# A change to a kernel

A Trainium2 kernel in raw Bass. Each change is traced through the code before it is run; then its result is given, and at the end why.

## The inputs

From the reference program:

~~~python
kernel_name = 'mk_seq_preln_d2_jaxref_r8_2521b6'
~~~

The reference program's inputs, by name, type and shape:

~~~text
L0_attn_x: float32 [2, 1024, 128]
L0_attn_w_qkv: float32 [384, 128]
L0_attn_w_proj: float32 [128, 128]
L0_attn_b_proj: float32 [128]
L0_attn_w_dwc: float32 [128, 3]
L0_attn_b_dwc: float32 [128]
L0_ffn_router_w: float32 [8, 128]
L0_ffn_w1: float32 [8, 128, 512]
L0_ffn_w2: float32 [8, 512, 128]
L1_attn_Wa: float32 [128, 128]
L1_attn_Wx: float32 [128, 128]
L1_attn_ba: float32 [128]
L1_attn_bx: float32 [128]
L1_attn_Lam: float32 [128]
L1_ffn_router_scale: float32 [128]
L1_ffn_router_w: float32 [128, 8]
L1_ffn_gating_w: float32 [8, 2, 256, 128]
L1_ffn_linear_w: float32 [8, 256, 128]
L1_ffn_per_expert_scale: float32 [8]
~~~

## The kernel

This version passes the check below. Parts that the changes do not touch are left out, as marked.

~~~python
import concourse.bass as bass
from concourse import mybir
from contextlib import ExitStack
BATCH, SEQ, CH = 2, 1024, 128
TOKENS = BATCH * SEQ
P = 128
TILES = TOKENS // P
TG = 4
GROUPS = TILES // TG
GT = TG * P
HEADS = 16
HD = CH // HEADS
FOCUS_EPS = 1e-6
LN_EPS = 1e-5
RMS_EPS = 1e-6
EXPERTS, TOP = 8, 2
HID0, HID1 = 512, 256
SLOT_TILES = TOKENS * TOP // P + EXPERTS - 1
# ... lines 19 to 24 left out
CHUNK = 1024
# ... lines 26 to 31 left out
def two_layers(nc, x, wqkv, wproj, cols, rows, wpack, wa, wx, out, upto=99):
    f32, f32r, i32, u32 = mybir.dt.float32, mybir.dt.float32r, mybir.dt.int32, mybir.dt.uint32
    ALU, ACT, AX = mybir.AluOpType, mybir.ActivationFunctionType, mybir.AxisListType
# ... lines 35 to 40 left out
    with ctx:
        def sb(name, shape, dt=f32):
            return ctx.enter_context(nc.sbuf_tensor(name, shape, dt))
        def sem(name):
            return ctx.enter_context(nc.semaphore(name))
        X = sb("X", [P, TILES, CH])
        XN = sb("XN", [P, TILES, CH])
        XNT = sb("XNT", [P, GROUPS, GT])
        BQ = sb("BQ", [P, 2, GROUPS, GT])
        O = sb("O", [P, BATCH, SEQ + 2])
# ... lines 51 to 57 stand in the diff
        WP = sb("WP", [P, CH])
        WK = sb("WK", [P, 3, CH])
        WA = sb("WA", [P, CH])
        WX = sb("WX", [P, CH])
        COLS = sb("COLS", [P, C_END])
        ROWS = sb("ROWS", [1, CH + EXPERTS])
        BIAS = sb("BIAS", [P, CH + EXPERTS])
        BD = sb("BD", [P, P])
        IDENT = sb("IDENT", [P, P])
        UPPER = sb("UPPER", [P, P])
        ONES = sb("ONES", [P, P])
        HEADM = sb("HEADM", [P, P])
        NEGHALF = sb("NEGHALF", [P, TG])
        PAD = sb("PAD", [P, XW])
        IOTA8 = sb("IOTA8", [P, EXPERTS])
# ... lines 73 to 83 stand in the diff
        RSTD = sb("RSTD", [P, 5, TILES])
        ALAM = sb("ALAM", [P, 1])
        RSC = sb("RSC", [P, EXPERTS])
# ... lines 87 to 105 left out
        xnt = XNT[:, :, :].rearrange("p g n -> p (g n)")
        xn = XN[:, :, :].rearrange("p t c -> p (t c)")
# ... lines 108 to 112 left out
        H = [xn[:, i * HID0:(i + 1) * HID0] for i in range(3)]
        G0 = [xnt[:, 512 + i * HID1:512 + (i + 1) * HID1] for i in range(3)]
        HH = [sb(f"HH{i}", [P, HID0], f32r) for i in range(3)]
        HL = [sb(f"HL{i}", [P, HID0], f32r) for i in range(3)]
# ... lines 117 to 122 stand in the diff
                at += low * UP_COLS
                return W[:, at:at + CHUNK]
            pairs = W[:, 2 * at:2 * (at + CHUNK)].rearrange("p (n two c) -> p n two c", two=2, c=CH)
            return pairs[:, :, low, :]
        def chunk(c):
            at = (c if c < CHUNKS0 else c - CHUNKS0) * CHUNK
            raw = RAW[:, c % 2, :]
# ... lines 130 to 137 stand in the diff
        for n in """stats aggr ve rstd norm xs0 xs1 xs2 xt xh xl h1 gel h ht hh hl y ys yo0 yo1 yo2
              meta sent yrow ylo ysfree""".split():
            s[n] = sem("s_" + n)
# ... lines 141 to 147 left out
        def sp_ffn(sp, l):
            B, RB = l * SLOT_TILES, l * 16 * (SLOT_TILES // 3)
            sp.wait_ge(s[f"padrow_{l}"], 1)
            for e in range(EXPERTS):
                r = sp.value_load(CNTI[0:1, l, 0, e:e + 1], min_val=e * REG, max_val=e * REG + TOKENS)
                sp.dma_start(slots_d[l][bass.ds(r, P), :], PAD[:, :]).then_inc(s[f"pads_{l}"], 16)
# ... lines 154 to 156 left out
            def load(j, i, u):
# ... lines 158 to 161 left out
                sp.dma_start(XS[u][:, :], slots_d[l][bass.ds(r, P), :]).then_inc(s[f"xs{u}"], 16)
            for u in range(3):
                load(slice(u, u + 1), None, u)
            with sp.Fori(1, SLOT_TILES // 3) as i:
                for u in range(3):
                    load(bass.ds(i * 3 + u, 1), i, u)
# ... lines 168 to 176 left out
        def _(sp):
            for g in range(GROUPS):
                sp.dma_start(X[:, g * TG:(g + 1) * TG, :], x_v[:, g * TG:(g + 1) * TG, :]
                             ).then_inc(s[f"x{g}"], 16)
                if g == 0:
                    sp.dma_start(WQKV[:, :], wqkv).then_inc(s["wqkv"], 16)
# ... lines 183 to 190 left out
            sp.wait_ge(s["const"], 11)
# ... lines 192 to 204 left out
            done = {1: "x1a", 2: "x1a", 3: "res_0", 4: "xc"}.get(upto, "res_1")
            for g in range(GROUPS):
                sp.wait_ge(s[done], g + 1)
# ... lines 208 to 250 left out
        def pool_combine(pool, l):
            for g in range(GROUPS):
                pool.wait_ge(s[f"yl{g}_{l}"], 16 * TOP)
                nc.gpsimd.tensor_tensor(Q[:, g], Q[:, g], K[:, g], ALU.add).then_inc(s[f"sum_{l}"], 1)
        @block.gpsimd
        def _(pool):
            g_ = nc.gpsimd
            c = [0]
            def const(ins, wait=True):
                c[0] += 1
                ins.then_inc(s["const"], 1)
                if wait:
                    pool.wait_ge(s["const"], c[0])
            const(g_.memset(NEGHALF[:, :], -0.5), False)
            const(g_.memset(ONES[:, :], 1.0), False)
            const(g_.memset(IDENT[:, :], 0.0), False)
            const(g_.memset(UPPER[:, :], 1.0), False)
            const(g_.memset(HEADM[:, :], 1.0), False)
            const(g_.memset(PAD[:, :], 0.0))
            const(g_.affine_select(out=IDENT[:, :], in_=IDENT[:, :], compare_op=ALU.not_equal, fill=1.0,
                                   base=0, pattern=[[-1, P]], channel_multiplier=1), False)
            const(g_.affine_select(out=UPPER[:, :], in_=UPPER[:, :], compare_op=ALU.is_gt, fill=0.0,
                                   base=0, pattern=[[1, P]], channel_multiplier=-1), False)
            hm = HEADM[:, :].rearrange("p (h d) -> p h d", d=HD)
            const(g_.affine_select(out=hm, in_=hm, compare_op=ALU.is_ge, fill=0.0,
                                   base=0, pattern=[[-HD, HEADS], [0, HD]], channel_multiplier=1))
            const(g_.affine_select(out=hm, in_=hm, compare_op=ALU.is_ge, fill=0.0,
                                   base=HD - 1, pattern=[[HD, HEADS], [0, HD]], channel_multiplier=-1), False)
            const(g_.memset(PAD[:, CH:CH + 1].bitcast(i32), NO_ROW), False)
            for l in range(2):
                const(g_.memset(MC[:, l, 0, :], 0.0), False)
# ... lines 282 to 289 stand in the diff
                          allow_small_or_imprecise_dtypes=True), False)
            const(g_.iota(JIDX[:, :], pattern=[[1, SLOT_TILES]], base=0, channel_multiplier=0,
                          allow_small_or_imprecise_dtypes=True))
            assert c[0] == NC_TOTAL, c[0]
# ... lines 294 to 296 left out
            def low(n, end=CHUNKS0):
                for _ in range(n):
                    k = wl[0]
                    if k >= end:
                        return
                    wl[0] += 1
# ... lines 303 to 326 stand in the diff
                g_.iota(PB[:, :, :, CH:CH + 1].rearrange("p k t a -> p k (t a)").bitcast(i32),
                        pattern=[[TOKENS, TOP], [P, TILES]], base=0, channel_multiplier=1).then_inc(s["dest"], 1)
# ... lines 329 to 338 left out
            if upto >= 4:
                pool.wait_ge(s["y"], SLOT_TILES)
                low(CHUNKS, CHUNKS)
                for g in range(GROUPS):
                    pool_rstd(pool, 2, g)
                for g in range(GROUPS):
                    pool.wait_ge(s["i"], g + 1)
                    g_.tensor_tensor(K[:, g], K[:, g], XNT[:, g], ALU.mult).then_inc(s["ix"], 1)
# ... lines 347 to 355 left out
        def act_copy(act, dst, src, sm):
            nc.scalar.activation(dst, src, ACT.Copy).then_inc(s[sm], 1)
        def act_route(act, l, g):
            act.wait_ge(s[f"nT_ps_{l}"], g + 1)
            act_copy(act, XNT[:, g], bank[g % 2][:, :], f"nT_{l}")
            if l == 1:
                for t in range(g * TG, (g + 1) * TG):
                    act.wait_ge(s["norm"], 3 * TILES + t + 1)
# ... lines 364 to 371 left out
        def act_ffn(act, l):
            B, RB = l * SLOT_TILES, l * 16 * (SLOT_TILES // 3)
            F = HID0 if l == 0 else HID1
            def first(u, n):
                act.wait_ge(s["xt"], B + n)
                act_copy(act, XH[u][:, :], bank[0][:, 0:P], "xh")
            def gelu(u, n, old):
                act.wait_ge(s["h1"], B + n)
                if old is not None:
                    act.wait_ge(s["ht"] if l == 0 else s["h"], old)
                if l == 0:
                    nc.scalar.activation(H[u][:, :], bank[1 + u][:, :], ACT.Gelu).then_inc(s["gel"], 1)
                else:
                    nc.scalar.activation(G0[u][:, :], bank[1 + u][:, 0:F], ACT.Gelu_apprx_tanh
                                         ).then_inc(s["gel"], 1)
            def high(u, n, old):
                act.wait_ge(s["ht"], B + n)
                if old is not None:
                    act.wait_ge(s["y"], B + old)
                act_copy(act, HH[u][:, 0:F], bank[4 + u][:, 0:F], "hh")
# ... lines 392 to 396 left out
                                     ).then_inc(s["ylo"], 1)
            def tile(j):
# ... lines 399 to 420 stand in the diff
            weigh_low(1, tile(last + 1), last + 2)
            weigh_low(2, tile(last + 2), last + 3)
        @block.scalar
        def _(act):
            a_ = nc.scalar
            act.dma_start(COLS[:, :], cols).then_inc(s["small"], 16)
            act.dma_start(ROWS[:, :], rows).then_inc(s["small"], 16)
            act.dma_start(WP[:, :], wproj).then_inc(s["wproj"], 16)
# ... lines 429 to 431 left out
            def high(n, end=CHUNKS0):
                for _ in range(n):
                    k = wh[0]
                    if k >= end:
                        return
                    wh[0] += 1
                    act.wait_ge(s[f"wraw{k % 2}"], 16 * (k // 2 + 1))
# ... lines 439 to 469 stand in the diff
                    act_route(act, 0, g)
                    if g >= 1:
# ... lines 472 to 475 left out
            if upto >= 4:
                act.wait_ge(s["y"], SLOT_TILES)
                high(CHUNKS, CHUNKS)
                act.wait_ge(s["small"], 32)
                a_.activation(ALAM[:, :], COLS[:, C_LAM:C_LAM + 1], ACT.Sigmoid).then_inc(s["alam"], 1)
                for g in range(GROUPS):
                    act.wait_ge(s["t3_ps"], g + 1)
                    act_copy(act, XNT[:, g], bank[g % 2][:, :], "t3")
# ... lines 484 to 486 left out
                    a_.activation(Q[:, g], bank[2 + g % 2][:, :], ACT.Sigmoid,
                                  bias=COLS[:, C_BA:C_BA + 1]).then_inc(s["r"], 1)
                    act.wait_ge(s["i_ps"], g + 1)
                    a_.activation(K[:, g], bank[4 + g % 2][:, :], ACT.Sigmoid,
                                  bias=COLS[:, C_BX:C_BX + 1]).then_inc(s["i"], 1)
                act.wait_ge(s["alam"], 1)
                for g in range(GROUPS):
                    act.wait_ge(s["r"], g + 1)
                    a_.activation(Q[:, g], Q[:, g], ACT.Exp, scale=-float(np.log(8.0))).then_inc(s["e"], 1)
                for g in range(GROUPS):
                    act.wait_ge(s["at"], g + 1)
                    act.wait_ge(s["t3_ps"], GROUPS)
                    a_.activation(XN[:, g * TG:(g + 1) * TG], Q[:, g].rearrange("p (t c) -> p t c", t=TG),
                                  ACT.Square).then_inc(s["t2"], 1)
# ... lines 501 to 511 left out
        def transposes(pe, dst, src, g, ln, sm_out):
            for t in range(TG):
                if ln is not None:
                    pe.wait_ge(s["norm"], ln * TILES + g * TG + t + 1)
                last = nc.tensor.transpose(dst[:, t * P:(t + 1) * P], src(t), IDENT[:, :])
            last.then_inc(s[sm_out], 1)
# ... lines 518 to 522 left out
        def pe_logits(pe, l, g):
            pe.wait_ge(s[f"nT_{l}"], g + 1)
            if l == 1:
                pe.wait_ge(s["rsc"], 1)
# ... lines 527 to 529 left out
            for t in range(TG):
                last = nc.tensor.matmul(bank[2 + g % 2][:, t * EXPERTS:(t + 1) * EXPERTS],
                                        XNT[:, g, t * P:(t + 1) * P], rw, start=True, stop=True)
            last.then_inc(s[f"logit_ps_{l}"], 1)
# ... lines 534 to 544 left out
        def pe_ffn(pe, l):
# ... lines 546 to 555 left out
            def xpose(u, i, old):
                pe.wait_ge(s[f"xs{u}"], RB + i)
                if old is not None:
                    pe.wait_ge(s["xl"], B + old)
                nc.tensor.transpose(bank[0][:, 0:P], XS[u][:, 0:CH], IDENT[:, :]).then_inc(s["xt"], 1)
            def up(u, n, old):
                e = expert(u)
                pe.wait_ge(s["xh"], B + n)
                pe.wait_ge(s["xl"], B + n)
                if old is not None:
                    pe.wait_ge(s["gel"] if l == 0 else s["h"], old)
                o = bank[1 + u][:, :]
                nc.tensor.matmul(o, XH[u][:, :], up_h[:, bass.ds(e, 1), :], start=True, stop=False)
                nc.tensor.matmul(o, XH[u][:, :], up_l[:, bass.ds(e, 1), :], start=False, stop=False)
                nc.tensor.matmul(o, XL[u][:, :], up_h[:, bass.ds(e, 1), :], start=False, stop=True
                                 ).then_inc(s["h1"], 1)
            def hxpose(u, n, old):
# ... lines 573 to 575 left out
                for k in range(F // P):
                    last = nc.tensor.transpose(bank[4 + u][:, k * P:(k + 1) * P], H[u][:, k * P:(k + 1) * P],
                                               IDENT[:, :])
                last.then_inc(s["ht"], 1)
            def down(u, n, old):
# ... lines 581 to 586 left out
                for k in range(nk):
                    ks = slice(k * P, (k + 1) * P)
                    nc.tensor.matmul(bank[7][:, 0:2 * CH], HH[u][:, ks], dn[:, bass.ds(e, 1), k, :],
                                     start=(k == 0), stop=False)
                for k in range(nk):
                    ks = slice(k * P, (k + 1) * P)
                    last = nc.tensor.matmul(bank[7][:, 0:CH], HL[u][:, ks], dn[:, bass.ds(e, 1), k, 0:CH],
                                            start=False, stop=(k == nk - 1))
                last.then_inc(s["y"], 1)
            last = SLOT_TILES - 3
            pe.wait_ge(s[f"table_{l}"], 1)
# ... lines 598 to 605 stand in the diff
                    down(0, 1, None)
# ... lines 607 to 621 stand in the diff
                    fetch(u + 1, slice(last + u + 1, last + u + 2))
            hxpose(2, last + 3, last)
            for u in (1, 2):
                down(u, last + u + 1, last + u)
        @block.tensor
        def _(pe):
            mm = nc.tensor.matmul
            pe.wait_ge(s["const"], NC_TOTAL)
            pe.wait_ge(s["small"], 32)
            pe.wait_ge(s["wproj"], 16)
            pe.wait_ge(s["bd"], 1)
            mm(bank[7][:, 0:CH], BD[:, :], WP[:, :], start=True, stop=False)
# ... lines 634 to 699 stand in the diff
                for t in range(TG):
                    for k in range(3):
                        at = first + t * P + k
# ... lines 703 to 725 stand in the diff
                    pe_logits(pe, l, g)
                    if g + 1 < GROUPS:
                        pe_route(pe, l, g + 1)
                    pe_rank(pe, l, g)
            if upto >= 2:
                pe.wait_ge(s["proj"], GROUPS)
                pe.wait_ge(s["x1a"], GROUPS)
# ... lines 733 to 735 left out
            if upto >= 4:
                pe.wait_ge(s["wawx"], 32)
                for g in range(GROUPS):
                    if g >= 2:
                        pe.wait_ge(s["t3"], g - 1)
                    transposes(pe, bank[g % 2], lambda t: XN[:, g * TG + t, :], g, 2, "t3_ps")
# ... lines 742 to 744 left out
                    mm(bank[2 + g % 2][:, :], WA[:, :], XNT[:, g], start=True, stop=True).then_inc(s["r_ps"], 1)
                    mm(bank[4 + g % 2][:, :], WX[:, :], XNT[:, g], start=True, stop=True).then_inc(s["i_ps"], 1)
                pe.wait_ge(s["ys"], SLOT_TILES)
                for g in range(GROUPS):
# ... lines 749 to 751 left out
                    b, first = g // 2, 1 + (g % 2) * GT
                    transposes(pe, bank[6 + g % 2], lambda t: O[:, b, first + t * P:first + (t + 1) * P], g,
# ... lines 754 to 757 left out
        def ln_stats(v, l, g, src):
            for t in range(g * TG, (g + 1) * TG):
                nc.vector.bn_stats(ST[:, l, t], src(t)).then_inc(s["stats"], 1)
            for t in range(g * TG, (g + 1) * TG):
                v.wait_ge(s["stats"], l * TILES + t + 1)
                nc.vector.bn_aggr(MV[:, l, t], ST[:, l, t]).then_inc(s["aggr"], 1)
            v.wait_ge(s["aggr"], l * TILES + TG * (g + 1))
            sl = slice(g * TG, (g + 1) * TG)
            nc.vector.tensor_scalar_add(VE[:, l, sl], MV[:, l, sl, 1], LN_EPS).then_inc(s["ve"], 1)
        def ln_norm(v, l, g, src, dst):
            v.wait_ge(s["rstd"], l * GROUPS + g + 1)
            for t in range(g * TG, (g + 1) * TG):
                nc.vector.tensor_scalar(dst(t), src(t), MV[:, l, t, 0:1], RSTD[:, l, t:t + 1],
                                        ALU.subtract, ALU.mult).then_inc(s["norm"], 1)
        def dve_route(v, l, g, chain):
# ... lines 773 to 781 left out
            v.wait_ge(s["norm"], (2 * l + 1) * TILES + TG * (g + 1))
# ... lines 783 to 785 left out
            if l == 1:
# ... lines 787 to 792 left out
                V.tensor_tensor(LG[:, l, sl], logit, SSQ[:, sl].unsqueeze(2).to_broadcast([P, TG, EXPERTS]),
                                ALU.mult).then_inc(s[f"lg_{l}"], 1)
# ... lines 795 to 813 left out
            for t in range(g * TG, (g + 1) * TG):
                if t % TG < TG - 1:
                    link(V.tensor_tensor(MC[:, l, t + 1], MC[:, l, t], M[:, l, t], ALU.add))
                else:
                    V.tensor_tensor(MC[:, l, t + 1], MC[:, l, t], M[:, l, t], ALU.add).then_inc(s[f"sel_{l}"], 1)
            v.wait_ge(s[f"sel_{l}"], g + 1)
        def dve_slots(v, l, g, chain):
# ... lines 821 to 853 left out
            else:
# ... lines 855 to 861 left out
                V.tensor_tensor(wt, prob, pr[:, :, 6:8], ALU.mult).then_inc(s[f"row_{l}"], 1)
        def dve_table(v, l, chain):
# ... lines 864 to 870 left out
            V.tensor_tensor(CNTI[:, l, 0], n, EBASE[:, :], ALU.add).then_inc(s[f"padrow_{l}"], 1)
# ... lines 872 to 875 left out
            full = [P, SLOT_TILES, EXPERTS]
# ... lines 877 to 885 left out
            link(V.scalar_tensor_tensor(TBL[:, l, 0], TR[:, 0], float(REG), TR[:, 1], ALU.mult, ALU.add))
            V.tensor_scalar_min(TBL[:, l, 1], TR[:, 0], float(EXPERTS - 1)).then_inc(s[f"table_{l}"], 1)
        def dve_ffn(v, l):
# ... lines 889 to 891 left out
            def xlow(u, j, n, ring):
                v.wait_ge(s["xh"], B + n)
                V.tensor_tensor(XL[u][:, :], bank[0][:, 0:P], XH[u][:, :].bitcast(f32), ALU.subtract
                                ).then_inc(s["xl"], 1)
                v.wait_ge(s[f"xs{u}"], RB + ring)
                V.tensor_copy(META[:, l, j, :], XS[u][:, CH:CH + 2].unsqueeze(1)).then_inc(s["meta"], 1)
            def weigh(u, j, n):
                w = META[:, l, j, 1]
                v.wait_ge(s["ylo"], B + n)
                V.scalar_tensor_tensor(YS[u][:, :], bank[7][:, 0:CH], w, YS[u][:, :], ALU.mult, ALU.add
                                       ).then_inc(s["ys"], 1)
            def gate(u, n, old):
                v.wait_ge(s["gel"], B + n)
                if old is not None:
                    v.wait_ge(s["ht"], B + old)
                V.tensor_tensor(H[u][:, 0:F], bank[1 + u][:, F:2 * F], G0[u][:, :], ALU.mult
                                ).then_inc(s["h"], 1)
            def hlow(u, n):
                v.wait_ge(s["hh"], B + n)
                V.tensor_tensor(HL[u][:, 0:F], bank[4 + u][:, 0:F], HH[u][:, 0:F].bitcast(f32), ALU.subtract
                                ).then_inc(s["hl"], 1)
            last, R = SLOT_TILES - 3, SLOT_TILES // 3
            def tile(j):
# ... lines 915 to 939 stand in the diff
                weigh(u, tile(last + u), last + u + 1)
        def dve_residual(v, l):
            for g in range(GROUPS):
                v.wait_ge(s[f"sum_{l}"], g + 1)
                sl = slice(g * TG, (g + 1) * TG)
                nc.vector.tensor_tensor(X[:, sl], X[:, sl], Q[:, g].rearrange("p (t c) -> p t c", t=TG), ALU.add
                                        ).then_inc(s[f"res_{l}"], 1)
        @block.vector
        def _(v):
            V = nc.vector
            xrow = lambda t: X[:, t, :]
            v.wait_ge(s["small"], 32)
            v.wait_ge(s["const"], NC_TOTAL)
# ... lines 953 to 1018 stand in the diff
            projected(3)
            pbrow = lambda t: PB[:, 0, t, 0:CH]
            def routing(l, before):
                chain = [0]
                before(0)
                ln_stats(v, 2 * l + 1, 0, xrow)
                for g in range(GROUPS):
                    if g + 1 < GROUPS:
                        before(g + 1)
                        ln_stats(v, 2 * l + 1, g + 1, xrow)
                    ln_norm(v, 2 * l + 1, g, xrow, pbrow)
# ... lines 1030 to 1034 left out
            if upto >= 2:
                v.wait_ge(s["x1a"], 2)
                def before0(g):
                    v.wait_ge(s["x1a"], g + 1)
# ... lines 1039 to 1042 left out
            if upto >= 4:
                v.wait_ge(s["res_0"], 1)
                ln_stats(v, 2, 0, xrow)
# ... lines 1046 to 1050 left out
                v.wait_ge(s["alam"], 1)
                for g in range(GROUPS):
                    v.wait_ge(s["e"], g + 1)
                    V.tensor_scalar_mul(Q[:, g], Q[:, g], ALAM[:, :]).then_inc(s["at"], 1)
                for g in range(GROUPS):
                    v.wait_ge(s["t2"], g + 1)
                    V.tensor_scalar(XN[:, g * TG:(g + 1) * TG], XN[:, g * TG:(g + 1) * TG], -1.0, 1.0,
                                    ALU.mult, ALU.add).then_inc(s["om"], 1)
                def recurrence(g):
                    v.wait_ge(s["sq"], g + 1)
                    v.wait_ge(s["ix"], g + 1)
                    V.tensor_tensor(K[:, g], K[:, g], XN[:, g * TG:(g + 1) * TG].rearrange("p t c -> p (t c)"),
                                    ALU.mult).then_inc(s["bt"], 1)
                    v.wait_ge(s["bt"], g + 1)
                    v.wait_ge(s["at"], g + 1)
                    if g:
                        v.wait_ge(s["yscan"], g)
                    b, first = g // 2, 1 + (g % 2) * GT
                    V.tensor_tensor_scan(O[:, b, first:first + GT], Q[:, g], K[:, g],
                                         0.0 if g % 2 == 0 else O[:, b, first - 1:first],
                                         ALU.mult, ALU.add).then_inc(s["yscan"], 1)
                def added(g):
                    v.wait_ge(s["yT"], g + 1)
                    V.tensor_tensor(X[:, g * TG:(g + 1) * TG, :],
                                    bank[6 + g % 2][:, :].rearrange("p (t c) -> p t c", t=TG),
                                    X[:, g * TG:(g + 1) * TG, :], ALU.add).then_inc(s["xc"], 1)
# ... lines 1077 to 1081 left out
            if upto >= 5:
                def before1(g):
                    added(g)
                    v.wait_ge(s["xc"], g + 1)
# ... lines 1086 to 1092 stand in the diff
    c = np.ascontiguousarray
    cols = np.concatenate([
        i["L0_attn_w_dwc"], i["L0_attn_b_dwc"][:, None], i["L1_attn_ba"][:, None], i["L1_attn_bx"][:, None],
# ... lines 1096 to 1100 left out
    gate = i["L1_ffn_gating_w"].transpose(3, 0, 1, 2).reshape(P, -1)
    lin = i["L1_ffn_linear_w"].reshape(EXPERTS, HID1 // P, P, CH).transpose(2, 0, 1, 3).reshape(P, -1)
    return {"x": c(i["L0_attn_x"]), "wqkv": c(i["L0_attn_w_qkv"].T), "wproj": c(i["L0_attn_w_proj"].T),
            "cols": c(cols), "rows": c(rows), "wpack": c(np.concatenate([w1, w2, gate, lin], axis=1)),
            "wa": c(i["L1_attn_Wa"]), "wx": c(i["L1_attn_Wx"])}
def kernel(**inputs):
# ... lines 1107 to 1112 left out
    args = [nc.dram_tensor(f"in_{n}", laid[n].shape, _mybir.dt.from_np(laid[n].dtype), kind="ExternalInput").ap()
            for n in _INS]
    out = nc.dram_tensor("out_0", (BATCH, SEQ, CH), _mybir.dt.float32, kind="ExternalOutput").ap()
    two_layers(nc, *args, out, upto=UPTO)
    r = _run(nc, [{f"in_{n}": laid[n] for n in _INS}], core_ids=[0])
    return r.results[0]["out_0"]
UPTO = 5
~~~

## The check

Each version is built for the chip and then run in the instruction-level simulator with its race detector on. The run must end, and the outputs must be finite and agree with the reference within bounds. A version can fail by a data race, a semaphore race, a deadlock, NaN or inf, wrong values, a read of memory that it has not written, or a refusal by the build. The simulator fills memory that was never written with NaN and refuses most reads of bytes that still belong to an earlier tile. The race detector takes semaphore waits and drains, with what follows from them, as order. Queue order serves between TensorE's matmuls and transposes, except in the row-tile case below; on another engine it does not order a compute instruction's write after an earlier compute instruction's read, whatever the distance. It also counts as data races, when nothing orders them, two engines on one PSUM bank and 32-partition quadrant, reads included; two matmuls from different row tiles of one tiling mode into one bank and quadrant; and two Pool instructions in which different Q7 cores both read or both write the same 16 partitions, the cores being counted from each operand's start partition. A wait on an engine's compute instruction covers its earlier compute instructions. Most reads of SBUF or PSUM bytes last written under another tensor's name are refused, padding included.

## Change 1, to the kernel above

~~~diff
--- before.py
+++ after.py
@@ -51,7 +51,7 @@
         PBF = sb("PBF", [P, TOP * TILES * XW])
         PB = PBF[:, :].rearrange("p (k t c) -> p k t c", k=TOP, t=TILES)
         SQ = PBF[:, 0:4 * GT].rearrange("p (a b n) -> p a b n", a=2, b=2)
-        REC = PBF[:, 4 * GT:8 * GT].rearrange("p (a b n) -> p a b n", a=2, b=2)
+        OTM = PBF[:, 4 * GT:6 * GT].rearrange("p (b t c) -> p b t c", b=2, t=TG)
         W = sb("W", [P, 2 * WRES], f32r)
         RAW = sb("RAW", [P, 2, CHUNK])
         WQKV = sb("WQKV", [P, 3 * CH])
@@ -73,11 +73,11 @@
         EBASE = sb("EBASE", [P, EXPERTS])
         JIDX = sb("JIDX", [P, SLOT_TILES])
         KV = sb("KV", [P, BATCH, CH])
-        KS = sb("KS", [P, BATCH, 1])
-        KSB = sb("KSB", [P, BATCH, CH])
-        V1 = sb("V1", [P, 2, TG, CH + 1])
-        KNT = sb("KNT", [P, 2, TG, CH])
-        REC3 = sb("REC3", [P, 2, GT])
+        KSB = sb("KSB", [P, BATCH, HEADS])
+        VR = sb("VR", [P, 2, TG, CH + HEADS])
+        S3 = sb("S3", [P, 2, TG, HEADS])
+        RD = sb("RD", [P, 2, TG, HEADS])
+        EPSC = sb("EPSC", [P, 1])
         ST = sb("ST", [P, 4, TILES, 6])
         MV = sb("MV", [P, 4, TILES, 2])
         VE = sb("VE", [P, 5, TILES])
@@ -117,6 +117,9 @@
         YS = [xnt[:, 1280 + i * CH:1280 + (i + 1) * CH] for i in range(3)]
         bank = [ctx.enter_context(nc.psum_tensor(f"bank{i}", [P, 512], f32)) for i in range(8)]
         Q, K = BQ[:, 0], BQ[:, 1]
+        v_bank = [bank[3], bank[7]] * 2
+        num_bank = [bank[6], bank[4]] * 2
+        den_bank = [bank[2], bank[1], bank[2], bank[5]]
         def part(c, low):
             at = (c if c < CHUNKS0 else c - CHUNKS0) * CHUNK
             if at < UP_COLS:
@@ -130,8 +133,8 @@
             return raw if at < UP_COLS else raw.rearrange("p (n c) -> p n c", c=CH)
         s = {}
         names = """x0 x1 x2 x3 wqkv wproj small wawx const dest wraw0 wraw1 whi wlo dumped out
-          xnT_ps xnT q k v uq uk vsb s1q s1k r1q r1k q1 k1 q2 k2 q3 k3 s3k r3k kn knT_ps knT kv kvb
-          num den rden o proj xb x1a dvc bias_ps bias wk bd rsc alam
+          xnT_ps xnT q k v rq rk q2 k2 q3 k3 s3 r3 vr kv kvb
+          num rden ot oT_ps o proj xb x1a bias_ps bias wk bd rsc alam
           t3_ps t3 r_ps i_ps r i e t2 om sq at ix bt yscan yT xc""".split()
         for n in names:
             s[n] = sem("s_" + n)
@@ -282,8 +285,7 @@
             for b in range(BATCH):
                 const(g_.memset(O[:, b, 0:1], 0.0), False)
                 const(g_.memset(O[:, b, SEQ + 1:SEQ + 2], 0.0), False)
-            for i in range(2):
-                const(g_.memset(V1[:, i, :, CH:CH + 1], 1.0), False)
+            const(g_.memset(EPSC[:, :], FOCUS_EPS), False)
             const(g_.iota(IOTA8[:, :], pattern=[[1, EXPERTS]], base=0, channel_multiplier=0,
                           allow_small_or_imprecise_dtypes=True), False)
             const(g_.iota(EBASE[:, :], pattern=[[REG, EXPERTS]], base=0, channel_multiplier=0,
@@ -303,24 +305,12 @@
                     pool.wait_ge(s["whi"], k + 1)
                     g_.tensor_tensor(part(k, 1), chunk(k), part(k, 0).bitcast(f32), ALU.subtract
                                      ).then_inc(s["wlo"], 1)
-            for st in range(GROUPS + 1):
-                if st >= 1:
-                    g = st - 1
-                    pool.wait_ge(s["r3k"], g + 1)
-                    g_.tensor_tensor(K[:, g], K[:, g], REC3[:, g % 2], ALU.mult).then_inc(s["kn"], 1)
-                low(2)
-                if st < GROUPS:
-                    g = st
-                    pool.wait_ge(s["k2"], g + 1)
-                    g_.tensor_tensor(K[:, g], SQ[:, 1, g % 2], K[:, g], ALU.mult).then_inc(s["k3"], 1)
-                    pool.wait_ge(s["q2"], g + 1)
-                    g_.tensor_tensor(Q[:, g], SQ[:, 0, g % 2], Q[:, g], ALU.mult).then_inc(s["q3"], 1)
-                    pool.wait_ge(s["bias"], 1)
-                    pool.wait_ge(s["norm"], TG * (g + 1))
-                    g_.tensor_tensor(X[:, g * TG:(g + 1) * TG, :], X[:, g * TG:(g + 1) * TG, :],
-                                     BIAS[:, 0:CH].unsqueeze(1).to_broadcast([P, TG, CH]), ALU.add
-                                     ).then_inc(s["xb"], 1)
-                low(1)
+            pool.wait_ge(s["bias"], 1)
+            for g in range(GROUPS):
+                pool.wait_ge(s["norm"], TG * (g + 1))
+                g_.tensor_tensor(X[:, g * TG:(g + 1) * TG, :], X[:, g * TG:(g + 1) * TG, :],
+                                 BIAS[:, 0:CH].unsqueeze(1).to_broadcast([P, TG, CH]), ALU.add
+                                 ).then_inc(s["xb"], 1)
             low(CHUNKS0)
             if upto >= 2:
                 pool.wait_ge(s["o"], GROUPS)
@@ -399,22 +389,22 @@
                 return slice(j, j + 1)
             first(0, 1)
             for u in range(3):
+                first((u + 1) % 3, u + 2)
                 gelu(u, u + 1, None)
-                first((u + 1) % 3, u + 2)
                 if u >= 1:
                     high(u - 1, u, None)
             weigh_low(0, tile(0), 1)
             with act.Fori(1, SLOT_TILES // 3 - 1) as i:
                 for u in range(3):
+                    first((u + 1) % 3, i * 3 + (u + 2))
                     gelu(u, i * 3 + (u + 1), i * 3 + (u - 2))
-                    first((u + 1) % 3, i * 3 + (u + 2))
                     high((u + 2) % 3, i * 3 + u, i * 3 + (u - 3) if u else None)
                     weigh_low((u + 1) % 3, bass.ds(i * 3 + (u - 2), 1), i * 3 + (u - 1))
             last = SLOT_TILES - 3
             for u in range(3):
-                gelu(u, last + u + 1, last + u - 2)
                 if u < 2:
                     first(u + 1, last + u + 2)
+                gelu(u, last + u + 1, last + u - 2)
                 high((u + 2) % 3, last + u, last + u - 3)
                 weigh_low((u + 1) % 3, tile(last + u - 2), last + u - 1)
             high(2, last + 3, last)
@@ -439,31 +429,35 @@
                     act_copy(act, part(k, 0), chunk(k), "whi")
             act.wait_ge(s["bias_ps"], 1)
             act_copy(act, BIAS[:, :], bank[7][:, 0:CH + EXPERTS], "bias")
-            for st in range(GROUPS + 1):
-                g = st
-                if st < GROUPS:
-                    act.wait_ge(s["xnT_ps"], g + 1)
-                    act_copy(act, XNT[:, g], bank[g % 2][:, :], "xnT")
-                    act.wait_ge(s["v"], g + 1)
-                    if g >= 2:
-                        act.wait_ge(s["kv"], g - 1)
-                    act_copy(act, V1[:, g % 2, :, 0:CH],
-                             bank[4][:, :].rearrange("p (t c) -> p t c", t=TG), "vsb")
-                    high(1)
-                    act.wait_ge(s["k1"], g + 1)
-                    if g >= 2:
-                        act.wait_ge(s["k3"], g - 1)
-                        act.wait_ge(s["q3"], g - 1)
-                    a_.activation(SQ[:, 1, g % 2], K[:, g], ACT.Square).then_inc(s["k2"], 1)
-                    act.wait_ge(s["q1"], g + 1)
-                    a_.activation(SQ[:, 0, g % 2], Q[:, g], ACT.Square).then_inc(s["q2"], 1)
-                if st >= 1:
-                    g = st - 1
-                    act.wait_ge(s["knT_ps"], g + 1)
-                    if g >= 2:
-                        act.wait_ge(s["kv"], g - 1)
-                    act_copy(act, KNT[:, g % 2], bank[5][:, :].rearrange("p (t c) -> p t c", t=TG), "knT")
-                high(2)
+            def turned(g):
+                act.wait_ge(s["xnT_ps"], g + 1)
+                act_copy(act, XNT[:, g], bank[g % 2][:, :], "xnT")
+            def squares(g):
+                act.wait_ge(s["k"], g + 1)
+                a_.activation(K[:, g], bank[2][:, :], ACT.Relu).then_inc(s["rk"], 1)
+                act.wait_ge(s["rk"], g + 1)
+                if g >= 2:
+                    act.wait_ge(s["k3"], g - 1)
+                a_.activation(SQ[:, 1, g % 2], K[:, g], ACT.Square, bias=EPSC[:, :]).then_inc(s["k2"], 1)
+                act.wait_ge(s["q"], g + 1)
+                a_.activation(Q[:, g], bank[4][:, :], ACT.Relu).then_inc(s["rq"], 1)
+                act.wait_ge(s["rq"], g + 1)
+                if g >= 2:
+                    act.wait_ge(s["q3"], g - 1)
+                a_.activation(SQ[:, 0, g % 2], Q[:, g], ACT.Square, bias=EPSC[:, :]).then_inc(s["q2"], 1)
+            def attention_out(g):
+                act.wait_ge(s["oT_ps"], g + 1)
+                act_copy(act, O[:, g // 2, 1 + (g % 2) * GT:1 + (g % 2 + 1) * GT], v_bank[g][:, :],
+                         "o")
+            turned(0)
+            for g in range(GROUPS):
+                if g + 1 < GROUPS:
+                    turned(g + 1)
+                squares(g)
+                high(1)
+            for g in range(GROUPS):
+                attention_out(g)
+                high(1)
             high(CHUNKS0)
             if upto >= 2:
                 for g in range(GROUPS):
@@ -598,8 +592,8 @@
             fetch(0, slice(0, 1))
             xpose(0, 16, None)
             for u in range(3):
+                xpose((u + 1) % 3, 16 * (1 + (u + 1) // 3), u + 1)
                 up(u, u + 1, None)
-                xpose((u + 1) % 3, 16 * (1 + (u + 1) // 3), u + 1)
                 if u >= 1:
                     hxpose(u - 1, u, None)
                 if u == 2:
@@ -607,15 +601,15 @@
                 fetch((u + 1) % 3, slice(u + 1, u + 2))
             with pe.Fori(1, SLOT_TILES // 3 - 1) as i:
                 for u in range(3):
+                    xpose((u + 1) % 3, (i + (1 + (u + 1) // 3)) * 16, i * 3 + (u + 1))
                     up(u, i * 3 + (u + 1), i * 3 + (u - 2))
-                    xpose((u + 1) % 3, (i + (1 + (u + 1) // 3)) * 16, i * 3 + (u + 1))
                     hxpose((u + 2) % 3, i * 3 + u, i * 3 + (u - 3) if u else None)
                     down((u + 1) % 3, i * 3 + (u - 1), i * 3 + (u - 2))
                     fetch((u + 1) % 3, bass.ds(i * 3 + (u + 1), 1))
             for u in range(3):
-                up(u, last + u + 1, last + u - 2)
                 if u < 2:
                     xpose(u + 1, 16 * (SLOT_TILES // 3), last + u + 1)
+                up(u, last + u + 1, last + u - 2)
                 hxpose((u + 2) % 3, last + u, last + u - 3)
                 down((u + 1) % 3, last + u - 1, last + u - 2)
                 if u < 2:
@@ -634,66 +628,62 @@
             mm(bank[7][:, 0:CH], ONES[0:1, :], ROWS[0:1, 0:CH], start=False, stop=True)
             mm(bank[7][:, CH:CH + EXPERTS], ONES[0:1, :], ROWS[0:1, CH:CH + EXPERTS], start=True, stop=True
                ).then_inc(s["bias_ps"], 1)
+            def turn(g):
+                if g >= 2:
+                    pe.wait_ge(s["xnT"], g - 1)
+                transposes(pe, bank[g % 2], lambda t: XN[:, g * TG + t, :], g, 0, "xnT_ps")
             def project(g):
                 if g == 0:
                     pe.wait_ge(s["wqkv"], 16)
-                if g >= 2:
-                    pe.wait_ge(s["xnT"], g - 1)
-                transposes(pe, bank[g % 2], lambda t: XN[:, g * TG + t, :], g, 0, "xnT_ps")
+                    pe.wait_ge(s["bias"], 1)
                 pe.wait_ge(s["xnT"], g + 1)
                 if g >= 1:
-                    pe.wait_ge(s["uk"], g)
-                mm(bank[3][:, :], WQKV[:, CH:2 * CH], XNT[:, g], start=True, stop=True).then_inc(s["k"], 1)
+                    pe.wait_ge(s["rk"], g)
+                for t in range(TG):
+                    last = mm(bank[2][:, t * P:(t + 1) * P], XNT[:, g, t * P:(t + 1) * P],
+                              WQKV[:, CH:2 * CH], start=True, stop=True)
+                last.then_inc(s["k"], 1)
                 if g >= 1:
-                    pe.wait_ge(s["uq"], g)
-                mm(bank[2][:, :], WQKV[:, 0:CH], XNT[:, g], start=True, stop=True).then_inc(s["q"], 1)
-                if g >= 1:
-                    pe.wait_ge(s["vsb"], g)
+                    pe.wait_ge(s["rq"], g)
+                mm(bank[4][:, :], WQKV[:, 0:CH], XNT[:, g], start=True, stop=True).then_inc(s["q"], 1)
+                if g >= 2:
+                    pe.wait_ge(s["vr"], g - 1)
                 for t in range(TG):
-                    last = mm(bank[4][:, t * P:(t + 1) * P], XNT[:, g, t * P:(t + 1) * P],
+                    last = mm(v_bank[g][:, t * P:(t + 1) * P], XNT[:, g, t * P:(t + 1) * P],
                               WQKV[:, 2 * CH:3 * CH], start=True, stop=True)
                 last.then_inc(s["v"], 1)
-            def head_sums(g):
-                pe.wait_ge(s["uk"], g + 1)
-                if g >= 1:
-                    pe.wait_ge(s["r3k"], g)
-                mm(bank[6][:, :], HEADM[:, :], K[:, g], start=True, stop=True).then_inc(s["s1k"], 1)
-                pe.wait_ge(s["uq"], g + 1)
-                if g >= 2:
-                    pe.wait_ge(s["knT"], g - 1)
-                mm(bank[5][:, :], HEADM[:, :], Q[:, g], start=True, stop=True).then_inc(s["s1q"], 1)
-            def cube_sums(g):
+            def kv_sum(g):
                 pe.wait_ge(s["k3"], g + 1)
-                pe.wait_ge(s["r1k"], g + 1)
-                mm(bank[6][:, :], HEADM[:, :], K[:, g], start=True, stop=True).then_inc(s["s3k"], 1)
-            def kv_sum(g):
-                pe.wait_ge(s["kn"], g + 1)
-                pe.wait_ge(s["r1q"], min(g + 2, GROUPS))
-                transposes(pe, bank[5], lambda t: K[:, g, t * P:(t + 1) * P], g, None, "knT_ps")
-                pe.wait_ge(s["knT"], g + 1)
-                pe.wait_ge(s["vsb"], g + 1)
-                if g == 0:
-                    pe.wait_ge(s["bias"], 1)
+                pe.wait_ge(s["vr"], g + 1)
                 if g == 2:
-                    pe.wait_ge(s["kvb"], 1)
+                    pe.wait_ge(s["kvb"], 2)
                 for t in range(TG):
-                    last = mm(bank[7][:, 0:CH + 1], KNT[:, g % 2, t, :], V1[:, g % 2, t, :],
+                    last = mm(bank[5][:, 0:CH + HEADS], K[:, g, t * P:(t + 1) * P], VR[:, g % 2, t, :],
                               start=(g % 2 == 0 and t == 0), stop=(g % 2 == 1 and t == TG - 1))
                 last.then_inc(s["kv"], 1)
             def attend(g):
-                pe.wait_ge(s["kvb"], g // 2 + 1)
+                pe.wait_ge(s["kvb"], 2 * (g // 2 + 1))
                 pe.wait_ge(s["q3"], g + 1)
-                pe.wait_ge(s["uk"], GROUPS)
-                pe.wait_ge(s["uq"], GROUPS)
-                if g >= 1:
-                    pe.wait_ge(s["rden"], g)
-                mm(bank[3][:, :], KSB[:, g // 2], Q[:, g], start=True, stop=True).then_inc(s["den"], 1)
-                if g >= 1:
-                    pe.wait_ge(s["o"], g)
-                mm(bank[2][:, :], KV[:, g // 2], Q[:, g], start=True, stop=True).then_inc(s["num"], 1)
+                pe.wait_ge(s["rk"], GROUPS)
+                pe.wait_ge(s["rq"], GROUPS)
+                pe.wait_ge(s["xnT"], GROUPS)
+                if g >= 2:
+                    pe.wait_ge(s["ot"], g - 1)
+                for t in range(TG):
+                    q_t = Q[:, g, t * P:(t + 1) * P]
+                    mm(num_bank[g][:, t * P:(t + 1) * P], q_t, KV[:, g // 2], start=True, stop=True)
+                    last = mm(den_bank[g][:, t * HEADS:(t + 1) * HEADS], q_t, KSB[:, g // 2], start=True, stop=True)
+                last.then_inc(s["num"], 1)
+            def turn_out(g):
+                pe.wait_ge(s["ot"], g + 1)
+                pe.wait_ge(s["vr"], GROUPS - 1 + g % 2)
+                if g >= 2:
+                    pe.wait_ge(s["o"], g - 1)
+                transposes(pe, v_bank[g], lambda t: OTM[:, g % 2, t, :], g, None, "oT_ps")
             def output(g):
                 pe.wait_ge(s["o"], 2 * (g // 2) + 2)
                 pe.wait_ge(s["wk"], 3)
+                pe.wait_ge(s["xnT"], GROUPS)
                 if g >= 2:
                     pe.wait_ge(s["x1a"], g - 1)
                 b, first = g // 2, (g % 2) * GT
@@ -703,23 +693,30 @@
                         last = mm(bank[g % 2][:, t * P:(t + 1) * P], O[:, b, at:at + P], WK[:, k, :],
                                   start=(k == 0), stop=(k == 2))
                 last.then_inc(s["proj"], 1)
-            for st in range(GROUPS):
-                project(st)
-                if st >= 1:
-                    cube_sums(st - 1)
-                head_sums(st)
-                if st >= 1:
-                    kv_sum(st - 1)
-            for g in (0, 1):
-                attend(g)
-            cube_sums(GROUPS - 1)
-            for g in (0, 1):
-                output(g)
-            kv_sum(GROUPS - 1)
-            for g in (2, 3):
-                attend(g)
-            for g in (2, 3):
-                output(g)
+            turn(0)
+            turn(1)
+            project(0)
+            turn(2)
+            project(1)
+            kv_sum(0)
+            turn(3)
+            project(2)
+            kv_sum(1)
+            project(3)
+            attend(0)
+            attend(1)
+            kv_sum(2)
+            turn_out(0)
+            turn_out(1)
+            kv_sum(3)
+            output(0)
+            output(1)
+            attend(2)
+            attend(3)
+            turn_out(2)
+            turn_out(3)
+            output(2)
+            output(3)
             def routing(l):
                 pe_route(pe, l, 0)
                 for g in range(GROUPS):
@@ -915,25 +912,25 @@
                 return slice(j, j + 1)
             xlow(0, tile(0), 1, 16)
             for u in range(3):
+                xlow((u + 1) % 3, tile(u + 1), u + 2, 16 * (1 + (u + 1) // 3))
                 if l == 1:
                     gate(u, u + 1, None)
-                xlow((u + 1) % 3, tile(u + 1), u + 2, 16 * (1 + (u + 1) // 3))
                 if u >= 1:
                     hlow(u - 1, u)
             weigh(0, tile(0), 1)
             with v.Fori(1, R - 1) as i:
                 for u in range(3):
+                    xlow((u + 1) % 3, bass.ds(i * 3 + (u + 1), 1), i * 3 + (u + 2), (i + (1 + (u + 1) // 3)) * 16)
+                    hlow((u + 2) % 3, i * 3 + u)
                     if l == 1:
                         gate(u, i * 3 + (u + 1), i * 3 + (u - 2))
-                    xlow((u + 1) % 3, bass.ds(i * 3 + (u + 1), 1), i * 3 + (u + 2), (i + (1 + (u + 1) // 3)) * 16)
-                    hlow((u + 2) % 3, i * 3 + u)
                     weigh((u + 1) % 3, bass.ds(i * 3 + (u - 2), 1), i * 3 + (u - 1))
             for u in range(3):
-                if l == 1:
-                    gate(u, last + u + 1, last + u - 2)
                 if u < 2:
                     xlow(u + 1, tile(last + u + 1), last + u + 2, 16 * R)
                 hlow((u + 2) % 3, last + u)
+                if l == 1:
+                    gate(u, last + u + 1, last + u - 2)
                 weigh((u + 1) % 3, tile(last + u - 2), last + u - 1)
             hlow(2, last + 3)
             for u in (1, 2):
@@ -953,66 +950,76 @@
             V.tensor_scalar_mul(BD[:, :], ONES[:, :], COLS[:, C_BDWC:C_BDWC + 1]).then_inc(s["bd"], 1)
             V.tensor_scalar_mul(RSC[:, :], COLS[:, C_R1:C_R1 + EXPERTS], COLS[:, C_RS:C_RS + 1]
                                 ).then_inc(s["rsc"], 1)
-            v.wait_ge(s["x0"], 16)
-            ln_stats(v, 0, 0, xrow)
-            for g in range(GROUPS):
-                if g + 1 < GROUPS:
-                    v.wait_ge(s[f"x{g + 1}"], 16)
-                    ln_stats(v, 0, g + 1, xrow)
-                ln_norm(v, 0, g, xrow, lambda t: XN[:, t, :])
-            v.wait_ge(s["wproj"], 16)
-            V.tensor_scalar_mul(WK[:, 0], WP[:, :], COLS[:, 0:1]).then_inc(s["wk"], 1)
-            V.tensor_scalar_mul(WK[:, 2], WP[:, :], COLS[:, 2:3]).then_inc(s["wk"], 1)
-            V.scalar_tensor_tensor(WK[:, 1], WP[:, :], COLS[:, 1:2], WP[:, :], ALU.mult, ALU.add
-                                   ).then_inc(s["wk"], 1)
-            def cube_norm(g):
-                v.wait_ge(s["s3k"], g + 1)
+            def cube(src, g, i, ready, done):
+                v.wait_ge(s[ready], g + 1)
+                V.scalar_tensor_tensor(src[:, g], src[:, g], FOCUS_EPS, SQ[:, i, g % 2], ALU.add, ALU.mult
+                                       ).then_inc(s[done], 1)
+            def features(g):
+                cube(K, g, 1, "k2", "k3")
+                cube(Q, g, 0, "q2", "q3")
+                v.wait_ge(s["k3"], g + 1)
+                V.tensor_reduce(S3[:, g % 2], K[:, g].rearrange("p (t h d) -> p t h d", t=TG, d=HD), AX.X, ALU.add
+                                ).then_inc(s["s3"], 1)
+                v.wait_ge(s["s3"], g + 1)
                 if g >= 2:
-                    v.wait_ge(s["kn"], g - 1)
-                V.reciprocal(REC3[:, g % 2], bank[6][:, :]).then_inc(s["r3k"], 1)
+                    v.wait_ge(s["kv"], g - 1)
+                V.reciprocal(VR[:, g % 2, :, CH:], S3[:, g % 2]).then_inc(s["r3"], 1)
+                v.wait_ge(s["r3"], g + 1)
+                v.wait_ge(s["v"], g + 1)
+                full = [P, TG, HEADS, HD]
+                V.tensor_tensor(VR[:, g % 2, :, 0:CH].rearrange("p t (h d) -> p t h d", d=HD),
+                                v_bank[g][:, :].rearrange("p (t h d) -> p t h d", t=TG, d=HD),
+                                VR[:, g % 2, :, CH:].unsqueeze(3).to_broadcast(full), ALU.mult).then_inc(s["vr"], 1)
             def kv_block(b):
                 v.wait_ge(s["kv"], 2 * b + 2)
-                V.tensor_scalar_add(KS[:, b], bank[7][:, CH:CH + 1], FOCUS_EPS).then_inc(s["dvc"], 1)
-                V.tensor_tensor(KV[:, b], bank[7][:, 0:CH], HEADM[:, :], ALU.mult).then_inc(s["dvc"], 1)
-                v.wait_ge(s["dvc"], 2 * b + 2)
-                V.tensor_scalar_mul(KSB[:, b], HEADM[:, :], KS[:, b]).then_inc(s["kvb"], 1)
+                V.tensor_tensor(KV[:, b], bank[5][:, 0:CH], HEADM[:, :], ALU.mult).then_inc(s["kvb"], 1)
+                V.scalar_tensor_tensor(KSB[:, b], bank[5][:, CH:CH + HEADS], FOCUS_EPS, HEADM[:, 0:P:HD],
+                                       ALU.add, ALU.mult).then_inc(s["kvb"], 1)
             def attended(g):
-                v.wait_ge(s["den"], g + 1)
-                v.wait_ge(s["q1"], GROUPS)
-                V.reciprocal(REC[:, 0, g % 2], bank[3][:, :]).then_inc(s["rden"], 1)
                 v.wait_ge(s["num"], g + 1)
+                V.reciprocal(RD[:, g % 2], den_bank[g][:, 0:TG * HEADS].rearrange(
+                    "p (t h) -> p t h", t=TG)).then_inc(s["rden"], 1)
                 v.wait_ge(s["rden"], g + 1)
-                V.tensor_tensor(O[:, g // 2, 1 + (g % 2) * GT:1 + (g % 2 + 1) * GT], bank[2][:, :],
-                                REC[:, 0, g % 2], ALU.mult).then_inc(s["o"], 1)
+                if g >= 2:
+                    v.wait_ge(s["oT_ps"], g - 1)
+                V.tensor_tensor(OTM[:, g % 2].rearrange("p t (h d) -> p t h d", d=HD),
+                                num_bank[g][:, :].rearrange("p (t h d) -> p t h d", t=TG, d=HD),
+                                RD[:, g % 2].unsqueeze(3).to_broadcast([P, TG, HEADS, HD]), ALU.mult
+                                ).then_inc(s["ot"], 1)
             def projected(g):
                 v.wait_ge(s["proj"], g + 1)
                 v.wait_ge(s["xb"], g + 1)
                 V.tensor_tensor(X[:, g * TG:(g + 1) * TG, :],
                                 bank[g % 2][:, :].rearrange("p (t c) -> p t c", t=TG),
                                 X[:, g * TG:(g + 1) * TG, :], ALU.add).then_inc(s["x1a"], 1)
-            for g in range(GROUPS):
-                v.wait_ge(s["k"], g + 1)
-                V.tensor_scalar(K[:, g], bank[3][:, :], 0.0, FOCUS_EPS, ALU.max, ALU.add).then_inc(s["uk"], 1)
-                v.wait_ge(s["q"], g + 1)
-                V.tensor_scalar(Q[:, g], bank[2][:, :], 0.0, FOCUS_EPS, ALU.max, ALU.add).then_inc(s["uq"], 1)
-                if g >= 1:
-                    cube_norm(g - 1)
-                v.wait_ge(s["s1k"], g + 1)
-                V.reciprocal(REC[:, 1, g % 2], bank[6][:, :]).then_inc(s["r1k"], 1)
-                v.wait_ge(s["s1q"], g + 1)
-                V.reciprocal(REC[:, 0, g % 2], bank[5][:, :]).then_inc(s["r1q"], 1)
-                v.wait_ge(s["r1k"], g + 1)
-                V.tensor_tensor(K[:, g], K[:, g], REC[:, 1, g % 2], ALU.mult).then_inc(s["k1"], 1)
-                v.wait_ge(s["r1q"], g + 1)
-                V.tensor_tensor(Q[:, g], Q[:, g], REC[:, 0, g % 2], ALU.mult).then_inc(s["q1"], 1)
-                if g == 2:
-                    kv_block(0)
+            def stats(g):
+                v.wait_ge(s[f"x{g}"], 16)
+                ln_stats(v, 0, g, xrow)
+            def norm(g):
+                ln_norm(v, 0, g, xrow, lambda t: XN[:, t, :])
+            stats(0)
+            stats(1)
+            norm(0)
+            stats(2)
+            norm(1)
+            v.wait_ge(s["wproj"], 16)
+            V.tensor_scalar_mul(WK[:, 0], WP[:, :], COLS[:, 0:1]).then_inc(s["wk"], 1)
+            V.tensor_scalar_mul(WK[:, 2], WP[:, :], COLS[:, 2:3]).then_inc(s["wk"], 1)
+            V.scalar_tensor_tensor(WK[:, 1], WP[:, :], COLS[:, 1:2], WP[:, :], ALU.mult, ALU.add
+                                   ).then_inc(s["wk"], 1)
+            norm(2)
+            features(0)
+            stats(3)
+            norm(3)
+            features(1)
+            features(2)
+            kv_block(0)
             attended(0)
             attended(1)
-            cube_norm(GROUPS - 1)
+            features(3)
+            kv_block(1)
             projected(0)
             projected(1)
-            kv_block(1)
             attended(2)
             attended(3)
             projected(2)
@@ -1086,7 +1093,7 @@
                 routing(1, before1)
                 dve_ffn(v, 1)
                 dve_residual(v, 1)
-NC_TOTAL = 22
+NC_TOTAL = 21
 _INS = ["x", "wqkv", "wproj", "cols", "rows", "wpack", "wa", "wx"]
 def layout(i):
     import numpy as np
~~~

### Trace

1. The hunks in order:
- PBF view: REC is replaced by OTM at columns 2048:3072.
- Buffers: KS, V1, KNT, REC3 go; VR, S3, RD, EPSC come; KSB becomes [P,2,16].
- Bank tables: v = 3,7,3,7; num = 6,4,6,4; den = 2,1,2,5.
- Semaphore names are changed. Pool loses two V1 memsets and gains EPSC; its attention work shrinks to xb.
- FFN on ACT, PE and DVE: `first`, `xpose`, `xlow` move ahead of `gelu`, `up`, `gate`; in the steady loop and the epilogue `gate` also follows `hlow`.
- ACT, PE and DVE attention are rewritten with K token-major; `o` is now incremented by ACT. NC_TOTAL goes from 22 to 21.

2. Constants. Through PAD's NO_ROW memset the count is 11, so `sp.wait_ge(s["const"], 11)` still means the same. MC gives 13, O 17, EPSC 18, IOTA8 19, EBASE 20, JIDX 21, which matches the assert. EPSC is read on ACT; ACT waits `bias_ps`, which PE raises after `pe.wait_ge(s["const"], NC_TOTAL)`. It is written before use.

3. Arithmetic. Old K was ((u/s1)^3)/sum, with u = relu+eps; s1 cancels, so u^3/S3 is equal. Q's scale cancels between num and den. `kv_sum` contracts 128 tokens of K against VR (v/S3 in 128 columns, 1/S3 in 16), giving [ch,144]. KV is masked by HEADM; KSB adds eps and masks with `HEADM[:, 0:P:HD]`, whose column h marks head h's rows. `attend` gives [token,128] and [token,16]; `turn_out` restores channel-major O. If a head is all zero, S3 = 8e-18 and 1/S3 is about 1.25e17; off-head products stay finite and are multiplied by 0. The denominator stays positive. No Inf follows.

4. Operands. VR's broadcast input has free dims (t 144, h 1, d 0), three of them, as the three 3-D patterns allow. `tensor_reduce` reads 4x16x8 along the free dim. Every DVE op has at most one PSUM input, and no GpSimd instruction touches PSUM. Removed buffers hold more bytes than the added ones. OTM ends at column 3072, below REC's old end of 4096.

5. PSUM banks, walked along PE's order:
- bank2: project(g) waits `rk` ≥ g; attend(0) waits rk ≥ 4; attend(2) waits ot ≥ 1, raised after rden 1.
- bank4: Q waits `rq`; attend(1) waits rq ≥ 4; attend(3) waits ot ≥ 2.
- bank3 and bank7: project(2) waits vr ≥ 1 and project(3) vr ≥ 2; turn_out(0) waits vr ≥ 3, turn_out(1) vr ≥ 4, turn_out(2) o ≥ 1, turn_out(3) o ≥ 2. The bias in bank7 is covered by `pe.wait_ge(s["bias"], 1)`.
- bank1: attend(1)'s den waits xnT ≥ 4; output(1) waits o ≥ 2, which follows ot 2 and hence rden 2.
- bank5: kv_sum(2) waits kvb ≥ 2, so both reads of block 0 are done; attend(3)'s den sits behind kvb ≥ 4.
Does another start clear bank5 between kv_sum(0) and kv_sum(1)? turn(3) and project(2) use banks 1, 2, 4, 3. The clear covers one bank only, so the open sum survives.

6. SBUF reuse. SQ slot 0 at g=2: ACT waits k3 ≥ 1 and q3 ≥ 1. VR at g=2: DVE waits kv ≥ 1, and PE raised it after vr ≥ 1, so DVE's own broadcast read is covered too. S3 at g=2 follows the r3 ≥ 1 wait made inside features(0). RD at g=2: num ≥ 3 implies PE waited ot ≥ 1. OTM slot 0 at g=2 waits oT_ps ≥ 1. For g=3 each value rises by one and still holds.

7. PBF reuse. Pool's `iota(PB...)` waits o ≥ 4: ACT's last copy follows oT_ps 4, hence ot 4, hence every earlier DVE access to SQ and OTM. DVE's pbrow writes come after proj 4, which has the same ancestry. This closes.

8. Deadlock in attention. DVE runs norm(2), features(0), stats(3), norm(3). features(0) needs v 1, k2 and q2, from project(0) and squares(0), which need only turns 0 and 1. turn(3) sits after kv_sum(0), which needs features(0), not norm(3). project(2) and project(3) need vr 1 and 2. kv_block(0) needs kv 2. attended(0) needs project(3), hence rk 3, then rk 4 from squares(3), whose SQ writes need k3 2 and q3 2. features(3) follows attended(1); turn_out(1) waits vr 4 and nothing in features(3) waits on that turn. output(0) and output(1) precede attend(2) on PE, as projected(0) and projected(1) precede attended(2) on DVE. No cycle.

9. Could weight splitting block it? ACT's `high` on chunk 2 follows squares(2). Refilling that RAW half should need `low` of chunk 0 (SP's loads are left out), and Pool reaches `low` only after norm 16. ACT has done turned(3) before that point, so norm 16 is met. Pool's xb precedes `low`, so projected is not held up. The preceding Pool lines 294 to 296 are left out and unchanged.

10. FFN reordering, XH. i=1,u=0: `first` writes tile 5 into XH[1], last read by up of tile 2. The new order drops the h1 ≥ 4 wait before it, but gelu of tile 3 already waited h1 ≥ 3. In the prologue u=2, tile 4 overwrites XH[0] after h1 ≥ 2. XL: xlow of tile 5 waits xh ≥ 5, which follows that same ACT wait. bank0: xpose of tile 5 waits xl ≥ 4, and xlow waited xh 4, so both readers are done.

11. FFN progress. Prologue: PE xpose 2 (xl 1), up 1, xpose 3 (xl 2), up 2, hx 1, xpose 4 (xl 3), up 3. DVE reaches xlow 3 after gate 1, which needs gel 1 from up 1. Steady l=1: hlow 3 waits hh 3, after gelu 4, which needs up 4 and h 1; none needs gate 4. PE's hx 4 comes in the next `u` step, after gate 4 can run. In the epilogue u=2, hlow of last+2 needs gelu of last+3 from PE's up, and gate follows before the final hxpose. It progresses. `gate` still waits `ht` for H; `gelu` still waits `h` for G0.

12. Weighing. The riskiest new access is den in bank1 and bank5 beside their earlier users; `pe.wait_ge(s["xnT"], GROUPS)` and the kvb waits close it. The main remaining doubt is builder acceptance of the stepped HEADM slice and the broadcast views. The forecast is a pass.

Verdict before the run: it passes the check (chance of passing: 87 in 100).

### Result

The version passed the check.

## Why change 1 passed

A near version failed with a data race:

~~~text
PsumBankConflict: PSUM bank conflict (core 0): DVE READ(bank2) and the earlier PE WRITE(bank2) both use PSUM bank 2, partitions 0-31, and nothing orders them: the earlier instruction is PE instruction #79 and engine DVE is only synchronized with PE instructions through #71.
Prior Instruction I-371 :  PE Matmult out=[dt.float32@bank2_set+112:[[512, 128], [1, 16]]] in=[dt.float32@KSB_set:[[32, 128], [1, 16]], dt.float32@BQ_set+896:[[4096, 128], [1, 128]]] start_tensor_calc=True stop_tensor_calc=True tile_size=(128, 128) tile_position=(0, 0)  update:S[s_num]++1
[cut]
~~~

From that version to this one (the hunks that bear on the fault; 6 others are left out):

~~~diff
--- before.py
+++ after.py
@@ -118,4 +118,7 @@
         bank = [ctx.enter_context(nc.psum_tensor(f"bank{i}", [P, 512], f32)) for i in range(8)]
         Q, K = BQ[:, 0], BQ[:, 1]
+        v_bank = [bank[3], bank[7]] * 2
+        num_bank = [bank[6], bank[4]] * 2
+        den_bank = [bank[2], bank[1], bank[2], bank[5]]
         def part(c, low):
             at = (c if c < CHUNKS0 else c - CHUNKS0) * CHUNK
@@ -664,11 +667,11 @@
                 pe.wait_ge(s["rk"], GROUPS)
                 pe.wait_ge(s["rq"], GROUPS)
+                pe.wait_ge(s["xnT"], GROUPS)
                 if g >= 2:
                     pe.wait_ge(s["ot"], g - 1)
                 for t in range(TG):
                     q_t = Q[:, g, t * P:(t + 1) * P]
-                    mm(bank[6 if g % 2 == 0 else 4][:, t * P:(t + 1) * P], q_t, KV[:, g // 2], start=True, stop=True)
-                    at = (g * TG + t) * HEADS
-                    last = mm(bank[2][:, at:at + HEADS], q_t, KSB[:, g // 2], start=True, stop=True)
+                    mm(num_bank[g][:, t * P:(t + 1) * P], q_t, KV[:, g // 2], start=True, stop=True)
+                    last = mm(den_bank[g][:, t * HEADS:(t + 1) * HEADS], q_t, KSB[:, g // 2], start=True, stop=True)
                 last.then_inc(s["num"], 1)
             def turn_out(g):
@@ -975,5 +978,5 @@
             def attended(g):
                 v.wait_ge(s["num"], g + 1)
-                V.reciprocal(RD[:, g % 2], bank[2][:, g * TG * HEADS:(g + 1) * TG * HEADS].rearrange(
+                V.reciprocal(RD[:, g % 2], den_bank[g][:, 0:TG * HEADS].rearrange(
                     "p (t h) -> p t h", t=TG)).then_inc(s["rden"], 1)
                 v.wait_ge(s["rden"], g + 1)
~~~

The tightest place is the denominator of `attend`. PE issues `attend(0)` and `attend(1)` back to back, and nothing makes `attend(1)` wait for DVE's `attended(0)`, whose reciprocal itself waits only `s["num"]` at 1. Order is absent there, so the two must use different PSUM banks.

In the near version both wrote bank 2, at column `(g * TG + t) * HEADS`. The reported matmul writes `bank2_set+112`, which is g = 1, t = 3: the last of `attend(1)`, PE #79. Each `attend` issues 8 matmuls, so #71 ends `attend(0)`, exactly what `num` 1 covers. The DVE read is likely the reciprocal of `attended(0)`; the message does not name it. Disjoint columns do not help: the message's rule is bank and partition quadrant, and the Trainium skill's PSUM page states the same hazard.

Now `den_bank = [bank[2], bank[1], bank[2], bank[5]]` puts g = 1 in bank 1. The added `pe.wait_ge(s["xnT"], GROUPS)` orders that write after ACT's copy of group 3 from bank 1. Bank 2 returns at g = 2 after `pe.wait_ge(s["ot"], g - 1)`, and bank 5 at g = 3 after `kvb` reaches 4, once `kv_block(1)` has read it. `num_bank` alternates 6 and 4 likewise.

On a chip. No chip run of this version is shown, and a pass in the simulator leaves that open.

The trace in hindsight. The forecast was right. Step 5 decided it: it walks banks 2, 1 and 5 under `den_bank` and quotes the `xnT`, `ot` and `kvb` waits. It does not spell out that `attended(0)` may overlap `attend(1)`, nor follow bank 6; the bank tables in step 1 close the first, and the `ot` ≥ 1 wait that step 5 gives for attend(2) closes the second. Recounts agree: 21 constants, OTM columns 2048:3072, `vr` 3 and 4 at `turn_out`. Step 9 rests partly on SP's left-out weight loads and says so. The pass settles the doubt in step 12: the builder takes the stepped `HEADM` slice and the broadcast views.

To carry over. When a change packs results of successive matmul groups into PSUM, check whether an engine reads one group while PE, with no wait between, writes the next into the same bank and quadrant; disjoint columns do not separate them.
